# A change to a kernel

A Trainium2 kernel in Tile for eight cores. Each change is traced through the code before it is run; then its result is given, and at the end why.

## The inputs

From the reference program:

~~~python
kernel_name = 'mk_adj_preln_d1_adj_r2_0ad647'
_drawn_inputs = setup_float32
def setup_float32(seed: int=0):
    np.random.seed(seed)
    _w = jnp.asarray
    def _rec_inputs():
        import jax
        import jax.numpy as jnp
        _gk = jax.random.key(0)
        x = 7.22e-05 + 1 * jax.random.normal(jax.random.fold_in(_gk, 1), (64, 128, 1024), jnp.float32)
        _a = jax.random.bernoulli(jax.random.fold_in(_gk, 2), 0.0625, (128, 128))
        _a = jnp.logical_or(_a, jnp.swapaxes(_a, -1, -2))
        _a = jnp.logical_or(_a, jnp.eye(128, dtype=bool))
        _af = _a.astype(jnp.float32)
        _af = _af * jax.random.uniform(jax.random.fold_in(_gk, 3), (128, 128), jnp.float32, 0.05, 0.27663)
        adj = _af
        return (x, adj)
    x, adj = _rec_inputs()
    def _L0_gnn_setup():
        import jax, jax.numpy as jnp
        import numpy as np
        N, B, T = (1024, 16, 128)
        key = jax.random.key(0)
        k1, k2, k3, k4 = jax.random.split(key, 4)
        x = jax.random.normal(k1, (B, T, N), dtype=jnp.float32)
        weight = jax.random.normal(k2, (T, T), dtype=jnp.float32) * (1.0 / np.sqrt(T))
        bias = jax.random.normal(k3, (T,), dtype=jnp.float32) * 0.01
        u = jax.random.uniform(k4, (N * N, 2), dtype=jnp.float32, minval=1e-06, maxval=1.0 - 1e-06)
        gumbel = -jnp.log(-jnp.log(u))
        return {'x': x, 'weight': weight, 'bias': bias, 'gumbel': gumbel}
    _L0_gnn_all = _L0_gnn_setup()
    _L0_gnn_in = {k: v for k, v in _L0_gnn_all.items() if k in ('bias', 'gumbel')}
    del _L0_gnn_all
    return {'x': x, 'adj': adj, 'L0_gnn_bias': _L0_gnn_in['bias'], 'L0_gnn_gumbel': _L0_gnn_in['gumbel']}
def setup_float32(seed=0):
    import zlib
    import numpy as np
    out = dict(_drawn_inputs(seed))
    spreads = {}
    factors = {'L0_gnn_bias': 8.0, 'L0_gnn_gumbel': 12.466}
    for name, (base, spread) in spreads.items():
        noise = np.random.default_rng([zlib.crc32(name.encode()), seed]).standard_normal(out[name].shape)
        drawn = base * np.exp(spread * noise) if base else spread * noise
        out[name] = jnp.asarray(drawn.astype(out[name].dtype))
    for name, factor in factors.items():
        out[name] = (out[name] * factor).astype(out[name].dtype)
    return out
def setup_inputs():
    return {k: jnp.asarray(v).astype(jnp.bfloat16) for k, v in setup_float32(0).items()}
~~~

## The kernel

This version passes the check below.

~~~python
import numpy as np
import concourse.bass as bass
from concourse import mybir
from concourse.libnrt import get_dma_mask_from_physical, logical_to_physical_core_id, PhysicalAddress
GROUPS = [list(range(8))]
ACT = mybir.ActivationFunctionType
ALU = mybir.AluOpType
ET = mybir.EngineType
BF = mybir.dt.bfloat16
F32 = mybir.dt.float32
EPS = 1e-5
LN_SCALE = float(2.0 ** 40)
def input_shard_spec():
    return {}
def _core(arm, r):
    return PhysicalAddress.from_phys(logical_to_physical_core_id(arm.logical - arm.logical % 8 + r))
def _engines(mask):
    return bin(mask).count("1")
def _after(tc, inst, dep):
    tc.add_manual_dep(inst.ins, dep.ins.name,
                      mybir.DependencyInfo(mybir.DependencyClass.Sync, mybir.DependencyReason.DATA), reason="order")
def kernel(tc, ins, outs):
    nc = tc.nc
    x, adj, bias, gum = ins["x"], ins["adj"], ins["L0_gnn_bias"], ins["L0_gnn_gumbel"]
    out = outs[0]
    V, S, G, T = nc.vector, nc.scalar, nc.gpsimd, nc.tensor
    ptab = np.arange(128)
    consts = np.zeros((128, 128 + 16 + 8), np.float32)
    consts[:, :128] = np.eye(128)
    consts[ptab, 128 + ptab % 16] = 1.0
    consts[ptab, 144 + ptab // 16] = 1.0
    ctab = nc.inline_tensor(consts)
    pid_s = nc.sync.partition_id()
    gview = gum[:, :].rearrange("(h r e j) two -> h r e (j two)", h=2, r=8, e=64, j=1024)
    keep = tc.alloc_tile_pool(name="keep", bufs=1)
    ps = tc.alloc_tile_pool(name="ps", bufs=1, space=bass.MemoryType.PSUM)
    xb = keep.tile([128, 8, 1024], BF, name="xb")
    xw = keep.tile([128, 8, 1024], BF, name="xw")
    y = [[keep.tile([128, 512], BF, name=f"y{h}_{b}") for b in range(8)] for h in range(2)]
    wall0 = keep.tile([128, 2, 8, 256], BF, name="wall0")
    wall1 = keep.tile([128, 8, 512], BF, name="wall1")
    wps = [keep.tile([128, n, 64], BF, name=f"wp{k}") for k, n in enumerate((4, 4, 8))]
    hb = keep.tile([128, 8, 1024], BF, name="hb")
    wt = keep.tile([128, 128], BF, name="wt")
    wb = keep.tile([128, 8, 128], BF, name="wb")
    mm = keep.tile([128, 1024], BF, name="mm")
    c2 = keep.tile([128, 1024], BF, name="c2")
    w = keep.tile([128, 8, 128], BF, name="w")
    ones = keep.tile([128, 128], BF, name="ones")
    fill = keep.tile([128, 512], BF, name="fill")
    tiny = keep.tile([128, 1], F32, name="tiny")
    lg = keep.tile([128, 129], F32, name="lg")
    dgr = keep.tile([128, 128], F32, name="dgr")
    dgc = keep.tile([128, 1], F32, name="dgc")
    dcn = keep.tile([128, 1, 1], F32, name="dcn")
    dinv_all = keep.tile([128, 8, 1], F32, name="dinv_all")
    bias_f = keep.tile([128, 1], F32, name="bias_f")
    bank = lambda n=512: ps.tile([128, n], F32, tag="bank", bufs=7, name="bank")
    pair = lambda: [bank(), bank()]
    with tc.sbuf_pool(name="early", bufs=1) as early:
        bcol = early.tile([128, 1], BF, name="bcol")
        xt = early.tile([128, 8, 1024], BF, name="xt")
        ct = early.tile([128, 152], F32, name="ct")
        grow = early.tile([128, 1024, 2], BF, name="grow")
        gcol = early.tile([128, 8, 2, 64, 2], BF, name="gcol")
        xa = early.tile([128, 1024], BF, name="xa")
        sta = early.tile([128, 64, 2], F32, name="sta")
        xs = [early.tile([128, 8, 2, 128], BF, name=f"nma{k}") for k in range(4)]
        junk = ps.tile([128, 512], F32, tag="junk", bufs=1, name="junk")
        S.preload_act_table_set("natural_log_exp_and_others")
        gv2 = gum[:, :].rearrange("(h c e h2 r e2) two -> h e c h2 r (e2 two)", h=2, c=8, e=64, h2=2, r=8, e2=64)
        for arm in tc.SwitchCoreId([ET.SP], n=128):
            r = arm.logical % 8
            for bo in range(8):
                nc.sync.dma_start(out=xt[:, bo, :], in_=x[8 * bo:8 * bo + 8, 16 * r:16 * r + 16, :])
                if bo == 1:
                    nc.sync.dma_start(out=ct[:], in_=ctab[:, :])
            for h in range(2):
                nc.sync.dma_start(out=grow[64 * h:64 * h + 64, :, :],
                                  in_=gview[h, r, :, :].rearrange("e (j two) -> e j two", two=2))
            for h in range(2):
                for h2 in range(2):
                    nc.sync.dma_start(out=gcol[64 * h:64 * h + 64, :, h2, :, :].rearrange("p c e two -> p c (e two)"),
                                      in_=gv2[h, :, :, h2, r, :])
            nc.sync.dma_start(out=wt[:], in_=adj[:, :])
            nc.sync.dma_start(out=bcol[:], in_=bias.rearrange("(p a) -> p a", a=1))
        xbl = [nc.sync.dma_start(out=xb[:, 2 * q:2 * q + 2, :],
                                 in_=x[bass.ds(pid_s * 8 + 2 * q, 2), :, :].rearrange("b t n -> t b n"))
               for q in range(4)]
        ident = ct[:, 0:128]
        sel = ct[:, 128:144]
        msk = ct[:, 144:152]
        G.memset(ones[:], 1.0)
        G.memset(fill[:], 1.0)
        epsc = early.tile([128, 1], F32, name="epsc")
        G.memset(epsc[:], EPS)
        lnb = early.tile([128, 1], F32, name="lnb")
        G.memset(lnb[:], float(0.5 * np.log(LN_SCALE)))
        G.memset(tiny[:], 1e-18)
        sel64 = early.tile([128, 16], F32, name="sel64")
        negi = early.tile([128, 1, 128], F32, name="negi")
        with tc.collective(replica_groups=GROUPS, sems=22,
                           shared_outs=[xa[:], sta[:], *[t[:] for t in xs], dinv_all[:], wall0[:], wall1[:]]) as cc, \
                tc.manual_schedule(engines={ET.PE, ET.Activation, ET.DVE, ET.Pool}):
            def busy(n, rhs):
                for _ in range(n):
                    T.matmul(junk[:], lhsT=ones[:], rhs=rhs, start=True, stop=True)
            nmr = early.tile([128, 8, 2], F32, name="nmr")
            var = early.tile([128, 8], F32, name="var")
            lnv = early.tile([128, 8], F32, name="lnv")
            selr = early.tile([128, 8, 16], BF, name="selr")
            drow = early.tile([128, 1024], F32, name="drow")
            dcol = early.tile([128, 8, 128], F32, name="dcol")
            dmin = early.tile([128, 8, 128], F32, name="dmin")
            pav = pair()
            hs = {}
            def total(bo):
                scv = early.tile([128, 1024], BF, name="scv", bufs=2)
                V.tensor_scalar(out=scv[:], in0=xt[:, bo, :], scalar1=-1.0 / 1024, scalar2=0.0,
                                op0=ALU.mult, op1=ALU.add, accum_out=nmr[:, bo, 0:1])
                scr = early.tile([128, 1024], BF, name="scr", bufs=2)
                S.activation(scr[:], xt[:, bo, :], ACT.Square, bias=nmr[:, bo, 0:1], accum_out=var[:, bo:bo + 1])
            def relu(bo, E=V):
                hs[bo] = early.tile([128, 1024], BF, name="h0", bufs=8)
                E.tensor_scalar(out=hs[bo][:], in0=xt[:, bo, :], scalar1=nmr[:, bo, 0:1], scalar2=0.0,
                                op0=ALU.add, op1=ALU.max)
            def rstd(a, z):
                S.activation(lnv[:, a:z], var[:, a:z], ACT.Ln, scale=1.0 / 1024, bias=epsc[:])
                S.activation(nmr[:, a:z, 1], lnv[:, a:z], ACT.Exp, scale=-0.5)
            def average(bo, E):
                E.tensor_scalar(out=selr[:, bo, :], in0=sel64[:], scalar1=nmr[:, bo, 1:2], scalar2=None, op0=ALU.mult)
                for q in range(2):
                    T.matmul(pav[q][0:16, :], lhsT=selr[:, bo, :],
                             rhs=hs[bo][:].rearrange("p (h c e) -> p c h e", h=2, c=8)[:, 4 * q:4 * q + 4],
                             start=(bo == 0), stop=(bo == 7))
            busy(8, fill[:])
            pid_v = nc.vector.partition_id()
            total(0)
            total(1)
            relu(0)
            V.tensor_scalar(out=sel64[:], in0=sel, scalar1=1.0 / 64, scalar2=None, op0=ALU.mult)
            V.tensor_scalar(out=negi[:, 0, :], in0=ident, scalar1=-1e30, scalar2=None, op0=ALU.mult)
            total(2)
            relu(1)
            busy(2, hs[1][:, 0:512])
            total(3)
            rstd(0, 3)
            relu(2)
            busy(2, hs[2][:, 0:512])
            total(4)
            relu(3)
            busy(2, hs[3][:, 0:512])
            total(5)
            relu(4)
            busy(2, hs[4][:, 0:512])
            for bo in range(3):
                average(bo, G)
            rstd(3, 6)
            total(6)
            relu(5)
            st6 = early.tile([128, 2, 6], F32, name="st6")
            for q in range(2):
                V.bn_stats(out=st6[:, q, :], in_=xt[:, 7, 512 * q:512 * q + 512])
            ag = early.tile([128, 2], F32, name="ag")
            V.bn_aggr(out=ag[:], in_=st6[:].rearrange("p a b -> p (a b)"))
            relu(6)
            V.tensor_scalar(out=nmr[:, 7, 0:1], in0=ag[:, 0:1], scalar1=-1.0, scalar2=None, op0=ALU.mult)
            V.tensor_scalar(out=var[:, 7:8], in0=ag[:, 1:2], scalar1=1024.0, scalar2=None, op0=ALU.mult)
            for bo in range(3, 6):
                average(bo, V)
            relu(7)
            rstd(6, 8)
            average(6, V)
            average(7, V)
            gr = grow[:].rearrange("p (h c e) two -> p h c e two", h=2, c=8)
            dr = drow[:].rearrange("p (c h e) -> p h c e", c=8, h=2)
            for h in range(2):
                for q in range(2):
                    G.tensor_tensor(out=dr[:, h, 4 * q:4 * q + 4], in0=gr[:, h, 4 * q:4 * q + 4, :, 1],
                                    in1=gr[:, h, 4 * q:4 * q + 4, :, 0], op=ALU.subtract)
            gc = gcol[:].rearrange("p c h e two -> p c (h e) two")
            def thresholds(qs):
                for q in qs:
                    G.tensor_tensor(out=dcol[:, q], in0=gc[:, q, :, 1], in1=gc[:, q, :, 0], op=ALU.subtract)
            thresholds(range(5))
            V.tensor_tensor(out=drow[:].rearrange("p (c d) -> p c d", c=8)[:, bass.ds(pid_v, 1), :],
                            in0=drow[:].rearrange("p (c d) -> p c d", c=8)[:, bass.ds(pid_v, 1), :], in1=negi[:], op=ALU.add)
            dT = pair()
            for c in range(8):
                T.transpose(out=dT[c // 4][:, 128 * (c % 4):128 * (c % 4) + 128], in_=drow[:, 128 * c:128 * c + 128], identity=ident)
            pay = early.tile([16, 1024], BF, name="pay")
            S.copy(pay[:, 0:512], pav[0][0:16, :])
            evac = V.tensor_copy(out=pay[:, 512:1024], in_=pav[1][0:16, :])
            for q in (2, 3):
                _after(tc, xbl[q], evac)
            inc = cc.remote_dma_broadcast_einops(xa[:], pay[:], remote_sem=cc.sems[0], repeat="R p f -> S (R p) f")
            cc.wait_inc(cc.sems[0], inc, acquire=[xa[:]])
            thresholds(range(5, 8))
            dTv = [t[:].rearrange("p (c d) -> p c d", c=4) for t in dT]
            strhs = early.tile([128, 8, 8, 2], F32, name="strhs")
            for k in range(2):
                V.tensor_tensor(out=strhs[:, :, :, k], in0=nmr[:, :, k].unsqueeze(2).to_broadcast([128, 8, 8]),
                                in1=msk.unsqueeze(1).to_broadcast([128, 8, 8]), op=ALU.mult)
            pst = bank(128)
            T.matmul(pst[0:16, :], lhsT=sel, rhs=strhs[:].rearrange("p a b c -> p (a b c)"), start=True, stop=True)
            pays = early.tile([16, 64, 2], F32, name="pays")
            S.copy(pays[:].rearrange("p a b -> p (a b)"), pst[0:16, :])
            inc = cc.remote_dma_broadcast_einops(sta[:], pays[:], remote_sem=cc.sems[1], repeat="R p b k -> S (R p) b k")
            cc.wait_inc(cc.sems[1], inc, acquire=[sta[:]])
            def minimum(q):
                V.tensor_tensor(out=dmin[:, 4 * q:4 * q + 4], in0=dTv[q], in1=dcol[:, 4 * q:4 * q + 4], op=ALU.min)
            minimum(0)
            minimum(1)
            V.tensor_copy(out=bias_f[:], in_=bcol[:])
            busy(5, fill[:])
            xav = xa[:].rearrange("p (c d) -> p c d", c=8)
            xo = early.tile([128, 1, 128], BF, name="xo")
            V.tensor_copy(out=xo[:], in_=xav[:, bass.ds(pid_v, 1), :])
            xof = xo[:, 0, :]
            sqo = early.tile([128, 128], BF, name="sqo")
            V.tensor_tensor(out=sqo[:], in0=xof, in1=xof, op=ALU.mult)
            pn, pnc = bank(128), bank(8)
            T.matmul(pn[:], lhsT=ones[:], rhs=sqo[:], start=True, stop=True)
            rn = early.tile([128, 136], F32, name="rn")
            def rnorm(dst, src):
                V.tensor_scalar(out=dst, in0=src, scalar1=1e-24, scalar2=None, op0=ALU.max)
                S.activation(dst, dst, ACT.Ln, scale=LN_SCALE)
                S.activation(dst, dst, ACT.Exp, scale=-0.5, bias=lnb[:])
            rnorm(rn[:, 8:136], pn[:])
            sq = early.tile([128, 1024], BF, name="sq")
            V.tensor_tensor(out=sq[:], in0=xa[:], in1=xa[:], op=ALU.mult)
            busy(2, fill[:])
            for c in range(8):
                T.matmul(pnc[:, c:c + 1], lhsT=sq[:, 128 * c:128 * c + 128], rhs=ones[:, 0:1], start=True, stop=True)
            xd = early.tile([128, 128], BF, name="xd")
            V.tensor_tensor(out=xd[:], in0=xof, in1=rn[:, 8:136], op=ALU.mult)
            rnorm(rn[:, 0:8], pnc[:])
            pc = pair()
            pcc = lambda c: pc[c // 4][:, 128 * (c % 4):128 * (c % 4) + 128]
            nm = early.tile([128, 8, 128], BF, name="nm")
            am = early.tile([128, 8, 128], BF, name="am")
            for c in range(8):
                T.matmul(pcc(c), lhsT=xav[:, c, :], rhs=xd[:], start=True, stop=True)
            for c in range(8):
                V.scalar_tensor_tensor(out=nm[:, c, :], in0=pcc(c), scalar=rn[:, c:c + 1],
                                       in1=dmin[:, c, :], op0=ALU.mult, op1=ALU.is_gt)
                if c % 2 == 1:
                    k = c // 2
                    inc = cc.remote_dma_broadcast_einops(xs[k][:], nm[:, 2 * k:2 * k + 2, :],
                                                         remote_sem=cc.sems[2 + k], repeat="R p c f -> S p R c f")
                    cc.wait_inc(cc.sems[2 + k], inc, acquire=[xs[k][:]])
            busy(10, fill[:])
            sto = early.tile([128, 8, 2], F32, name="sto")
            hv = hb[:].rearrange("p b (c d) -> p b c d", c=8)
            amf = am[:].rearrange("p c d -> p (c d)")
            wf = w[:].rearrange("p c d -> p (c d)")
            V.tensor_copy(out=sto[:], in_=sta[:, bass.ds(pid_v * 8, 8), :])
            for b in range(8):
                lastw = G.tensor_scalar(out=wb[:, b, :], in0=wt[:], scalar1=sto[:, b, 1:2], scalar2=None, op0=ALU.mult)
            tc.hold_ready_signals(GROUPS, lastw.ins, stream="land")
            for c in range(8):
                V.scalar_tensor_tensor(out=am[:, c, :], in0=pcc(c), scalar=rn[:, c:c + 1],
                                       in1=dcol[:, c, :], op0=ALU.mult, op1=ALU.is_gt)
            for b in range(8):
                V.tensor_scalar(out=hb[:, b, :].rearrange("p (c h e) -> p h c e", c=8, h=2),
                                in0=xb[:, b, :].rearrange("p (h c e) -> p h c e", h=2, c=8),
                                scalar1=sto[:, b, 0:1], scalar2=0.0, op0=ALU.add, op1=ALU.max)
            pcm = pair()
            def hw(b):
                px = pair()
                for c in range(8):
                    T.matmul(px[c // 4][:, 128 * (c % 4):128 * (c % 4) + 128], lhsT=hv[:, b, c, :], rhs=wb[:, b, :], start=True, stop=True)
                return px
            def hw_out(b, px):
                for q in range(2):
                    S.copy(xw[:, 4 * q:4 * q + 4, 128 * b:128 * b + 128], px[q][:].rearrange("p (c o) -> p c o", c=4))
            def common(k):
                for r in range(8):
                    for c in range(2):
                        T.matmul(pcm[r // 4][:, 128 * (r % 4):128 * (r % 4) + 128], lhsT=xs[k][:, r, c, :], rhs=nm[:, 2 * k + c, :],
                                 start=(k == 0 and c == 0 and r % 4 == 0), stop=(k == 3 and c == 1 and r % 4 == 3))
            common(0)
            busy(1, fill[:])
            common(1)
            hw_out(0, hw(0))
            common(2)
            common(3)
            def gate(q):
                V.scalar_tensor_tensor(out=mm[:, 512 * q:512 * q + 512], in0=pcm[q][:], scalar=1.0,
                                       in1=amf[:, 512 * q:512 * q + 512], op0=ALU.is_gt, op1=ALU.mult)
            for q in range(2):
                gate(q)
                S.square(c2[:, 512 * q:512 * q + 512], pcm[q][:])
            pdg, pdc = bank(128), bank(1)
            px1 = hw(1)
            busy(2, fill[:])
            for q in range(2):
                sl = slice(512 * q, 512 * q + 512)
                V.tensor_tensor(out=wf[:, sl], in0=mm[:, sl], in1=c2[:, sl], op=ALU.mult)
            for cs in ((0, 1, 2, 3), (4, 5, 6, 7)):
                for c in cs:
                    T.matmul(pdc[:], lhsT=w[:, c, :], rhs=ones[:, 0:1], start=(c == 0), stop=(c == 7))
                for c in cs:
                    T.matmul(pdg[:], lhsT=ones[:], rhs=w[:, c, :], start=(c == 0), stop=(c == 7))
            S.activation(lg[:, 128:129], pdc[:], ACT.Ln, bias=tiny[:])
            S.activation(lg[:, 0:128], pdg[:], ACT.Ln, bias=tiny[:])
            S.activation(dgc[:], lg[:, 128:129], ACT.Exp, scale=-0.5)
            S.activation(dgr[:], lg[:, 0:128], ACT.Exp, scale=-0.5)
            V.scalar_tensor_tensor(out=dcn[:, 0, :], in0=pdc[:], scalar=0.0, in1=dgc[:], op0=ALU.is_gt, op1=ALU.mult)
            inc = cc.remote_dma_broadcast_einops(dinv_all[:], dcn[:], remote_sem=cc.sems[18], repeat="R p a f -> S p (R a) f")
            cc.wait_inc(cc.sems[18], inc, acquire=[dinv_all[:]])
            def wnorm(k, c0, c1, e0):
                V.tensor_tensor(out=wps[k][:], in0=w[:, c0:c1, e0:e0 + 64],
                                in1=dgr[:, e0:e0 + 64].unsqueeze(1).to_broadcast([128, c1 - c0, 64]), op=ALU.mult)
            for k in range(2):
                wnorm(k, 4 * k, 4 * k + 4, 0)
                inc = cc.remote_dma_broadcast_einops(wall0[:, k], wps[k][:].rearrange("p c e -> p (c e)"),
                                                     remote_sem=cc.sems[19 + k], repeat="R p f -> S p R f")
                cc.wait_inc(cc.sems[19 + k], inc, acquire=[wall0[:, k]])
            wnorm(2, 0, 8, 64)
            inc = cc.remote_dma_broadcast_einops(wall1[:], wps[2][:].rearrange("p c e -> p (c e)"),
                                                 remote_sem=cc.sems[21], repeat="R p f -> S p R f")
            cc.wait_inc(cc.sems[21], inc, acquire=[wall1[:]])
            hw_out(1, px1)
            for b in range(2, 8):
                hw_out(b, hw(b))
            busy(2, fill[:])
    with tc.sbuf_pool(name="landp", bufs=1) as lp:
        land = [[lp.tile([128, 7, 512], BF, name=f"land{h}_{b}") for b in range(8)] for h in range(2)]
        pieces = [(0, 0, 0, 256), (0, 0, 256, 512)] + [(h, b, 0, 512) for h in range(2) for b in range(8) if (h, b) != (0, 0)]
        with tc.collective(replica_groups=GROUPS, sems=17, stream="land",
                           shared_outs=[l[:] for row in land for l in row]) as cc:
            w0 = wall0[:].rearrange("p k d (c e) -> p k c d e", c=4)
            w1 = wall1[:].rearrange("p d (c e) -> p c d e", c=8)
            po = {}
            def product(h, b):
                po[b % 4] = bank()
                for c in range(8):
                    T.matmul(po[b % 4][:], lhsT=xw[:, c, 128 * b:128 * b + 128],
                             rhs=w1[:, c] if h else w0[:, c // 4, c % 4], start=(c == 0), stop=(c == 7))
            def result(h, b, a, z):
                V.scalar_tensor_tensor(out=y[h][b][:, a:z], in0=po[b % 4][:, a:z], scalar=bias_f[:],
                                       in1=xb[:, b, 512 * h + a:512 * h + z], op0=ALU.add, op1=ALU.add)
            def scale(b):
                for c in range(8):
                    V.tensor_scalar(out=xw[:, c, 128 * b:128 * b + 128], in0=xw[:, c, 128 * b:128 * b + 128],
                                    scalar1=dinv_all[:, c, :], scalar2=None, op0=ALU.mult)
            def gather(ps):
                for arm in tc.SwitchCoreId([ET.Pool], n=128):
                    rank = arm.logical % 8
                    to = _core(arm, 0)
                    if rank != 0:
                        mask = get_dma_mask_from_physical(arm.pa.phys, to.phys)
                        for i in ps:
                            h, b, a, z = pieces[i]
                            cc.remote_dma(land[h][b][:, rank - 1, a:z], y[h][b][:, a:z], remote_sem=cc.sems[i],
                                          pid=to.pnc, routing_id=to.rid, dma_engine_mask=mask)
                    else:
                        cc.wait_entry_barrier(synchronizes=[])
                        n = sum(_engines(get_dma_mask_from_physical(_core(arm, r).phys, arm.pa.phys)) for r in range(1, 8))
                        for i in ps:
                            h, b, a, z = pieces[i]
                            cc.wait_inc(cc.sems[i], n, acquire=[land[h][b][:, :, a:z]])
            with tc.manual_schedule(engines={ET.PE, ET.Activation, ET.DVE}):
                scale(0)
                scale(1)
                for c in range(8):
                    S.mul(xw[:, c, 512:1024], xw[:, c, 512:1024], dinv_all[:, c, :])
                for b in range(4):
                    product(0, b)
                    if b == 0:
                        scale(2)
                        result(0, 0, 0, 256)
                        result(0, 0, 256, 512)
                        scale(3)
                    else:
                        result(0, b, 0, 512)
                for h in range(2):
                    for b in range(8):
                        if h or b > 3:
                            product(h, b)
                            result(h, b, 0, 512)
            gather(range(17))
        ov = out.rearrange("(r b) o n -> b o r n", b=8)
        for arm in tc.SwitchCoreId([ET.SP], n=128):
            if arm.logical % 8 == 0:
                def own(i):
                    h, b, a, z = pieces[i]
                    nc.sync.dma_start(out=out[b, :, 512 * h + a:512 * h + z], in_=y[h][b][:, a:z])
                def rest(i):
                    h, b, a, z = pieces[i]
                    nc.sync.dma_start(out=ov[b, :, 1:8, 512 * h + a:512 * h + z], in_=land[h][b][:, :, a:z])
                own(0)
                own(1)
                for i in range(len(pieces)):
                    rest(i)
                    if i and i + 1 < len(pieces):
                        own(i + 1)
    ps.release()
    keep.release()
~~~

## The check

Each version is built for the chip and then run in the instruction-level simulator with its race detector on. The run must end, and the outputs must be finite and agree with the reference within bounds. A version can fail by a data race, a semaphore race, a deadlock, NaN or inf, wrong values, a read of memory that it has not written, or a refusal by the build. The simulator fills memory that was never written with NaN and refuses most reads of bytes that still belong to an earlier tile. Tile gives a tile its slot at its first write; tiles of one tag take their slots in the order in which the code first writes them, while other ready work may be reordered; a deadlock over slots is found when the kernel is built.

## Change 1, to the kernel above

~~~diff
--- before.py
+++ after.py
@@ -32,11 +32,25 @@
     ctab = nc.inline_tensor(consts)
     pid_s = nc.sync.partition_id()
     gview = gum[:, :].rearrange("(h r e j) two -> h r e (j two)", h=2, r=8, e=64, j=1024)
+    def gather(cc, pieces):
+        for arm in tc.SwitchCoreId([ET.Pool], n=128):
+            rank = arm.logical % 8
+            to = _core(arm, 0)
+            if rank != 0:
+                mask = get_dma_mask_from_physical(arm.pa.phys, to.phys)
+                for src, dst, sem in pieces:
+                    cc.remote_dma(dst[:, rank - 1, :], src, remote_sem=sem,
+                                  pid=to.pnc, routing_id=to.rid, dma_engine_mask=mask)
+            else:
+                cc.wait_entry_barrier(synchronizes=[])
+                n = sum(_engines(get_dma_mask_from_physical(_core(arm, r).phys, arm.pa.phys)) for r in range(1, 8))
+                for src, dst, sem in pieces:
+                    cc.wait_inc(sem, n, acquire=[dst])
     keep = tc.alloc_tile_pool(name="keep", bufs=1)
     ps = tc.alloc_tile_pool(name="ps", bufs=1, space=bass.MemoryType.PSUM)
     xb = keep.tile([128, 8, 1024], BF, name="xb")
     xw = keep.tile([128, 8, 1024], BF, name="xw")
-    y = [[keep.tile([128, 512], BF, name=f"y{h}_{b}") for b in range(8)] for h in range(2)]
+    y = [[None if h == b == 0 else keep.tile([128, 512], BF, name=f"y{h}_{b}") for b in range(8)] for h in range(2)]
     wall0 = keep.tile([128, 2, 8, 256], BF, name="wall0")
     wall1 = keep.tile([128, 8, 512], BF, name="wall1")
     wps = [keep.tile([128, n, 64], BF, name=f"wp{k}") for k, n in enumerate((4, 4, 8))]
@@ -55,6 +69,8 @@
     dcn = keep.tile([128, 1, 1], F32, name="dcn")
     dinv_all = keep.tile([128, 8, 1], F32, name="dinv_all")
     bias_f = keep.tile([128, 1], F32, name="bias_f")
+    land00 = keep.tile([128, 7, 512], BF, name="land0_0")
+    y00 = [keep.tile([128, 256], BF, name=f"y0_0{k}") for k in range(2)]
     bank = lambda n=512: ps.tile([128, n], F32, tag="bank", bufs=7, name="bank")
     pair = lambda: [bank(), bank()]
     with tc.sbuf_pool(name="early", bufs=1) as early:
@@ -99,8 +115,8 @@
         G.memset(tiny[:], 1e-18)
         sel64 = early.tile([128, 16], F32, name="sel64")
         negi = early.tile([128, 1, 128], F32, name="negi")
-        with tc.collective(replica_groups=GROUPS, sems=22,
-                           shared_outs=[xa[:], sta[:], *[t[:] for t in xs], dinv_all[:], wall0[:], wall1[:]]) as cc, \
+        with tc.collective(replica_groups=GROUPS, sems=24,
+                           shared_outs=[xa[:], sta[:], *[t[:] for t in xs], dinv_all[:], wall0[:], wall1[:], land00[:]]) as cc, \
                 tc.manual_schedule(engines={ET.PE, ET.Activation, ET.DVE, ET.Pool}):
             def busy(n, rhs):
                 for _ in range(n):
@@ -142,17 +158,17 @@
             V.tensor_scalar(out=negi[:, 0, :], in0=ident, scalar1=-1e30, scalar2=None, op0=ALU.mult)
             total(2)
             relu(1)
-            busy(2, hs[1][:, 0:512])
+            busy(3, hs[1][:, 0:512])
             total(3)
             rstd(0, 3)
             relu(2)
-            busy(2, hs[2][:, 0:512])
+            busy(3, hs[2][:, 0:512])
             total(4)
             relu(3)
-            busy(2, hs[3][:, 0:512])
+            busy(3, hs[3][:, 0:512])
             total(5)
             relu(4)
-            busy(2, hs[4][:, 0:512])
+            busy(3, hs[4][:, 0:512])
             for bo in range(3):
                 average(bo, G)
             rstd(3, 6)
@@ -318,83 +334,69 @@
                                                      remote_sem=cc.sems[19 + k], repeat="R p f -> S p R f")
                 cc.wait_inc(cc.sems[19 + k], inc, acquire=[wall0[:, k]])
             wnorm(2, 0, 8, 64)
-            inc = cc.remote_dma_broadcast_einops(wall1[:], wps[2][:].rearrange("p c e -> p (c e)"),
-                                                 remote_sem=cc.sems[21], repeat="R p f -> S p R f")
-            cc.wait_inc(cc.sems[21], inc, acquire=[wall1[:]])
-            hw_out(1, px1)
-            for b in range(2, 8):
-                hw_out(b, hw(b))
-            busy(2, fill[:])
-    with tc.sbuf_pool(name="landp", bufs=1) as lp:
-        land = [[lp.tile([128, 7, 512], BF, name=f"land{h}_{b}") for b in range(8)] for h in range(2)]
-        pieces = [(0, 0, 0, 256), (0, 0, 256, 512)] + [(h, b, 0, 512) for h in range(2) for b in range(8) if (h, b) != (0, 0)]
-        with tc.collective(replica_groups=GROUPS, sems=17, stream="land",
-                           shared_outs=[l[:] for row in land for l in row]) as cc:
             w0 = wall0[:].rearrange("p k d (c e) -> p k c d e", c=4)
             w1 = wall1[:].rearrange("p d (c e) -> p c d e", c=8)
-            po = {}
-            def product(h, b):
-                po[b % 4] = bank()
-                for c in range(8):
-                    T.matmul(po[b % 4][:], lhsT=xw[:, c, 128 * b:128 * b + 128],
-                             rhs=w1[:, c] if h else w0[:, c // 4, c % 4], start=(c == 0), stop=(c == 7))
-            def result(h, b, a, z):
-                V.scalar_tensor_tensor(out=y[h][b][:, a:z], in0=po[b % 4][:, a:z], scalar=bias_f[:],
-                                       in1=xb[:, b, 512 * h + a:512 * h + z], op0=ALU.add, op1=ALU.add)
             def scale(b):
                 for c in range(8):
                     V.tensor_scalar(out=xw[:, c, 128 * b:128 * b + 128], in0=xw[:, c, 128 * b:128 * b + 128],
                                     scalar1=dinv_all[:, c, :], scalar2=None, op0=ALU.mult)
-            def gather(ps):
-                for arm in tc.SwitchCoreId([ET.Pool], n=128):
-                    rank = arm.logical % 8
-                    to = _core(arm, 0)
-                    if rank != 0:
-                        mask = get_dma_mask_from_physical(arm.pa.phys, to.phys)
-                        for i in ps:
-                            h, b, a, z = pieces[i]
-                            cc.remote_dma(land[h][b][:, rank - 1, a:z], y[h][b][:, a:z], remote_sem=cc.sems[i],
-                                          pid=to.pnc, routing_id=to.rid, dma_engine_mask=mask)
-                    else:
-                        cc.wait_entry_barrier(synchronizes=[])
-                        n = sum(_engines(get_dma_mask_from_physical(_core(arm, r).phys, arm.pa.phys)) for r in range(1, 8))
-                        for i in ps:
-                            h, b, a, z = pieces[i]
-                            cc.wait_inc(cc.sems[i], n, acquire=[land[h][b][:, :, a:z]])
+            def first(p0, cs):
+                for c in cs:
+                    for q in p0:
+                        T.matmul(po0[q][:], lhsT=xw[:, c, 0:128], rhs=w0[:, c // 4, c % 4, 4 * q:4 * q + 4],
+                                 start=(c == 0), stop=(c == 7))
+            scale(0)
+            scale(1)
+            hw_out(1, px1)
+            for b in (2, 3):
+                hw_out(b, hw(b))
+            po0 = [bank(256), bank(256)]
+            first((0, 1), range(4))
+            hw_out(4, hw(4))
+            first((0,), range(4, 8))
+            first((1,), range(4, 8))
+            for q in range(2):
+                V.scalar_tensor_tensor(out=y00[q][:], in0=po0[q][:], scalar=bias_f[:], in1=xb[:, 0, 256 * q:256 * q + 256],
+                                       op0=ALU.add, op1=ALU.add)
+            scale(2)
+            gather(cc, [(y00[q][:], land00[:, :, 256 * q:256 * q + 256], cc.sems[22 + q]) for q in range(2)])
+            inc = cc.remote_dma_broadcast_einops(wall1[:], wps[2][:].rearrange("p c e -> p (c e)"),
+                                                 remote_sem=cc.sems[21], repeat="R p f -> S p R f")
+            cc.wait_inc(cc.sems[21], inc, acquire=[wall1[:]])
+            for b in range(5, 8):
+                hw_out(b, hw(b))
+    with tc.sbuf_pool(name="landp", bufs=1) as lp:
+        pieces = [(h, b) for h in range(2) for b in range(8)][1:]
+        land = {p: lp.tile([128, 7, 512], BF, name="land%d_%d" % p) for p in pieces}
+        with tc.collective(replica_groups=GROUPS, sems=15, stream="land", shared_outs=[t[:] for t in land.values()]) as cc:
+            def product(h, b):
+                po = bank()
+                for c in range(8):
+                    T.matmul(po[:], lhsT=xw[:, c, 128 * b:128 * b + 128],
+                             rhs=w1[:, c] if h else w0[:, c // 4, c % 4], start=(c == 0), stop=(c == 7))
+                V.scalar_tensor_tensor(out=y[h][b][:], in0=po[:], scalar=bias_f[:],
+                                       in1=xb[:, b, 512 * h:512 * h + 512], op0=ALU.add, op1=ALU.add)
             with tc.manual_schedule(engines={ET.PE, ET.Activation, ET.DVE}):
-                scale(0)
-                scale(1)
                 for c in range(8):
                     S.mul(xw[:, c, 512:1024], xw[:, c, 512:1024], dinv_all[:, c, :])
-                for b in range(4):
-                    product(0, b)
-                    if b == 0:
-                        scale(2)
-                        result(0, 0, 0, 256)
-                        result(0, 0, 256, 512)
+                for h, b in pieces:
+                    product(h, b)
+                    if (h, b) == (0, 1):
                         scale(3)
-                    else:
-                        result(0, b, 0, 512)
-                for h in range(2):
-                    for b in range(8):
-                        if h or b > 3:
-                            product(h, b)
-                            result(h, b, 0, 512)
-            gather(range(17))
+            gather(cc, [(y[h][b][:], land[h, b][:], cc.sems[i]) for i, (h, b) in enumerate(pieces)])
         ov = out.rearrange("(r b) o n -> b o r n", b=8)
         for arm in tc.SwitchCoreId([ET.SP], n=128):
             if arm.logical % 8 == 0:
-                def own(i):
-                    h, b, a, z = pieces[i]
-                    nc.sync.dma_start(out=out[b, :, 512 * h + a:512 * h + z], in_=y[h][b][:, a:z])
-                def rest(i):
-                    h, b, a, z = pieces[i]
-                    nc.sync.dma_start(out=ov[b, :, 1:8, 512 * h + a:512 * h + z], in_=land[h][b][:, :, a:z])
-                own(0)
-                own(1)
-                for i in range(len(pieces)):
-                    rest(i)
-                    if i and i + 1 < len(pieces):
-                        own(i + 1)
+                for q in range(2):
+                    nc.sync.dma_start(out=out[0, :, 256 * q:256 * q + 256], in_=y00[q][:])
+                for q in range(2):
+                    nc.sync.dma_start(out=ov[0, :, 1:8, 256 * q:256 * q + 256], in_=land00[:, :, 256 * q:256 * q + 256])
+                    h, b = pieces[q]
+                    nc.sync.dma_start(out=out[b, :, 512 * h:512 * h + 512], in_=y[h][b][:])
+                for i, (h, b) in enumerate(pieces):
+                    nc.sync.dma_start(out=ov[b, :, 1:8, 512 * h:512 * h + 512], in_=land[h, b][:])
+                    if i + 2 < len(pieces):
+                        h, b = pieces[i + 2]
+                        nc.sync.dma_start(out=out[b, :, 512 * h:512 * h + 512], in_=y[h][b][:])
     ps.release()
     keep.release()
~~~

### Trace

1. Hunks in order.
 a. `gather(cc, pieces)` becomes a generic helper over (src, dst, sem).
 b. `y[0][0]` becomes None. `y00` (two [128,256] BF) and `land00` ([128,7,512] BF) join `keep`.
 c. The first collective goes from 22 to 24 semaphores, and `land00[:]` joins its `shared_outs`.
 d. Four `busy(2, hs[..])` calls become `busy(3, ..)`, on the `junk` bank.
 e. In the first collective's tail, `w0`, `w1`, `scale` and a new `first` are defined. The order is then `scale(0)`, `scale(1)`, `hw_out(1, px1)`, `hw` 2 and 3, `po0` (two "bank" tiles), `first`, `hw_out(4, ..)`, `first`, the `y00` results, `scale(2)`, `gather` on sems 22 and 23, the `wall1` broadcast on sem 21, then `hw` 5 to 7. The last `busy(2, fill[:])` is gone.
 f. The second collective has 15 pieces and 15 semaphores. `scale(0..2)` and the piece (0,0) products leave it.
 g. The output DMAs on SP are reordered.

2. Space. `keep` before: xb, xw, y and hb are 4 × 16384 = 65536. wall0 and wall1 add 16384, giving 81920. wps adds 2048 (83968) and wt 256 (84224). wb, mm, c2 and w add 8192 (92416), ones and fill 1280 (93696). lg and dgr add 1028, and tiny, dgc, dcn, bias_f and dinv_all about 48, giving about 94772. The old landp was 16 × 7168 = 114688, for a total of about 209460.
 After: y loses 1024 and y00 gains 1024. land00 adds 7168 to `keep`, and landp has 15 × 7168 = 107520. The total is again about 209460, against about 208 KiB. One land tile moved between pools, so the sum does not grow. The `early` phase is about 102 KB plus 93 KB, well below that limit.

3. `busy(3, ...)` only adds a third overwriting matmul with `start=True, stop=True` into `junk`, reading `hs[k]` already written by `relu(k)`. TensorE matmuls complete in program order, and nothing reads `junk`. Closed.

4. New matmul operands. `w0` is "p k c d e"; `w0[:, c // 4, c % 4, 4 * q:4 * q + 4]` is 4 ranks × 64 = 256 columns, matching `bank(256)`. For c=0, q=0 it takes k=0, c=0, ranks 0..3; for c=5, q=1 it takes k=1, c=1, ranks 4..7; for c=7 it takes k=1, c=3. Columns d·64+e of half 0 agree with `xb[:, 0, 256 * q:256 * q + 256]`. The shapes are right, and wall0[:, 0] and wall0[:, 1] are acquired on sems 19 and 20 before these reads.

5. Do the two accumulation groups opened together by `first((0, 1), range(4))` clear each other's written-bits? The Trainium skill says a first matmul clears the bits over its own 2 KiB bank on the quadrants it writes. `po0[0]` and `po0[1]` are separate tiles padded to a bank each, so the two starts hit different banks. hw(4) between the halves uses another pair.

6. Slots of tag "bank", 7 of them. At hw(4), po0 holds 2 and hw(4) takes 2, leaving 3 for pairs still being copied out. px1 is freed by `hw_out(1, px1)`, which comes before hw(2) in the code. po0 is freed by the two `y00` instructions on DVE, which need only PE work written earlier. hw(5), hw(6) and hw(7) follow those. No cycle over slots appears.

7. `scale` on `xw`. Which instructions write xw block by block? Block 0, xw[:, :, 0:128], is written by `hw_out(0, hw(0))`, between `common(1)` and `common(2)`. Block 1, columns 128:256, is written from PSUM only by `hw_out(1, px1)`. The line `px1 = hw(1)` fills PSUM alone. So `scale(0)` reads written data.
 For `scale(1)`, the first trip is c=0: `V.tensor_scalar(out=xw[:, 0, 128:256], in0=xw[:, 0, 128:256], scalar1=dinv_all[:, 0, :], ...)`. A middle trip reads xw[:, 4, 128:256] and the last xw[:, 7, 128:256]. The line `hw_out(1, px1)` stands after `scale(1)`.
 Is there an earlier writer? `xw` is a `keep` tile with no DMA and no memset, and the only functions writing it are `hw_out`, `scale` and the later `S.mul`. In the earlier version `scale(1)` stood in the second collective, after every `hw_out`. Here it has moved ahead of its producer.

8. Could tracking reorder the two? Dependencies follow the code order of accesses. `scale(1)` reads and writes the block, and the later `S.copy` in `hw_out(1, px1)` then writes it, so the copy must follow the scale. That edge makes the wrong order firm: DVE reads 8 × 128 columns that no instruction has written. This holds on every core and every schedule, with no race, since the edges order the accesses.

9. Consequence if the read were tolerated. The read gives NaN, the products are NaN, and then `hw_out(1, px1)` overwrites all of block 1 with unscaled values. `scale(1)` never runs again, and the later `S.mul` covers only columns 512:1024. `product(0, 1)` and `product(1, 1)` would use xw without dinv, so batch 1 of each core would be wrong though finite. The first symptom remains the unwritten read.

10. Other blocks. `scale(2)` follows hw_out(2), and `scale(3)` in the second collective follows hw_out(3). Blocks 4 to 7 are copied before `S.mul`. Only block 1 is out of order.

11. Gather in the first collective. Could rank 0 block the others? Its waits on sems 22 and 23 need y00 from ranks 1 to 7, which need the dinv and wall0 broadcasts, and rank 0 issues both of these earlier. They do not need wall1 from rank 0, so there is no cycle. sems 22 and 23 exist (24 allocated), and each has one use. How the builder treats a core switch inside the manual schedule, and a second entry-barrier wait, is not in the printed lines, so the verdict does not rest on it.

12. Outputs. Pieces are 15, and the stores of `y[h][b]` cover q = 0, 1 and then i+2 up to index 14. Each (h, b) is stored once, and piece (0,0) through y00 and land00.

13. Weighing. The certain fault is `scale(1)` reading xw[:, :, 128:256] before `hw_out(1, px1)`, its first writer. It is met before the y00 gather, the products and the outputs. The NaN and the unscaled batch 1 follow from it. The forecast is that the run is stopped for a read of memory never written, with a NaN report as the nearest alternative wording of the same fault.

Verdict before the run: it reads memory that it has not written, or goes out of bounds (chance of passing: 3 in 100).

### Result

The version read memory that it had not written, or went out of bounds.

~~~text
concourse.bass_interp.WorkerFailure: Worker process crashed during simulation: 1 (exit code 1), 2 (exit code 1), 4 (exit code 1), 5 (exit code 1), 6 (exit code 1)
Worker 1 raised RuntimeError: Attempt to read data for sbuf tensor xw_104 (id: 7) accessed memory that's uninitialized
(The other workers' errors are in this exception's `raised`, and on stderr.)
~~~

## Trying a fix

Step 7 found this fault: worker 1's uninitialized `xw_104` is `xw`, whose columns 128:256 `scale(1)` reads before `hw_out(1, px1)` first writes them. Swapping these two lines supplies the writer and, by step 9, keeps dinv in batch 1.

~~~diff
--- before.py
+++ after.py
@@ -347,6 +347,6 @@
                                  start=(c == 0), stop=(c == 7))
             scale(0)
+            hw_out(1, px1)
             scale(1)
-            hw_out(1, px1)
             for b in (2, 3):
                 hw_out(b, hw(b))
~~~

Block 1 is now copied out of `px1`, then scaled once, and both of its products come later. DVE waits for the ScalarE copy, which needs only earlier TensorE work, so no cycle arises, and no slot or space total changes. The first fault may have hidden one in the early `gather`: the core switch inside the manual schedule, its entry-barrier wait, or the use of semaphores 22 and 23. That keeps the chance below certainty. Chance of passing: 80 in 100.

The patched version passed the check.

The pass confirms that the order of `hw_out(1, px1)` and `scale(1)` was the fault, and that the `gather` the forecast doubted raises nothing in the check; the patched version was not run on a chip. The patch cures the fault and keeps all the rest of the change. It gives up only the place of `scale(1)` ahead of the copy. Placing `hw_out(1, px1)` above `scale(0)` would mend it too.

## Why change 1 failed

The deciding rule, that a block is written before it is read and scaled in place, comes from the code and the message. A chip would be harmed too (not run): the late copy would overwrite the scaled block, and `product(0, 1)` and `product(1, 1)` would use it without `dinv_all`.

The trace in hindsight. The forecast before the run of change 1 was right. Step 7 decided it by listing every writer of `xw` and placing `hw_out(1, px1)` after `scale(1)`; step 8 made that order firm.

Recounted: the space total is about 209460 both times (94772 + 114688, then 101940 + 107520). `hw(4)` leaves 7 − 2 − 2 = 3 slots.

One step has a false premise. Step 11 treats "Its waits on sems 22 and 23" as something rank 0 could stall on. `cc.wait_inc` executes nothing and holds no engine by default; later accesses of `land00` on that core wait. Its finding of no cycle stands.

Step 11's doubt about the core switch and the second entry barrier is settled for the checker: the patched version keeps `gather` there and passes.

To carry over. When an instruction that reads a tile is moved earlier, an in-place scaling included, list for each block it reads the instruction that first writes that block, and check that this writer stands above the reader in the code; a matmul result still in PSUM does not count as the block being written.
